# A change to a kernel

A Trainium2 kernel in Tile for eight cores. Each change is traced through the code before it is run; then its result is given, and at the end why.

## The inputs

From the reference program:

~~~python
kernel_name = 'mk_xattn_ffn_d1_seqx_r4_77a25b'
~~~

The reference program's inputs, by name, type and shape, before any split over the cores:

~~~text
x: bfloat16 [4, 1024, 256]
ctx_1024: bfloat16 [4, 154, 256]
L0_xattn_ln_m_g: bfloat16 [256]
L0_xattn_ln_m_b: bfloat16 [256]
L0_xattn_ln_l_g: bfloat16 [256]
L0_xattn_ln_l_b: bfloat16 [256]
L0_xattn_Wq: bfloat16 [256, 1024]
L0_xattn_Wkv: bfloat16 [256, 2048]
L0_xattn_Wout: bfloat16 [1024, 256]
L0_ffn_Wg: bfloat16 [256, 8]
L0_ffn_bg: bfloat16 [8]
L0_ffn_W1: bfloat16 [8, 256, 1024]
L0_ffn_b1: bfloat16 [8, 1024]
L0_ffn_W2: bfloat16 [8, 1024, 256]
L0_ffn_b2: bfloat16 [8, 256]
~~~

## The kernel

This version passes the check below.

~~~python
from contextlib import ExitStack
from concourse import mybir, bass
from concourse.replica_groups import get_cc_xor_peer_info
F32 = mybir.dt.float32
BF = mybir.dt.bfloat16
I32 = mybir.dt.int32
AF = mybir.ActivationFunctionType
ALU = mybir.AluOpType
AX = mybir.AxisListType
R_MAX, R_MIN = 1e25, 1e-30
def input_shard_spec():
    return {
        "x": (("core_a", "core_b"), None, None),
        "ctx_1024": (("core_a", "core_b"), None, None),
    }
def exact(tc, ins, xown, gbf, idn, wg, bgr, pri, w1, w2, b1f, fin):
    nc = tc.nc
    x, ctx = ins["x"], ins["ctx_1024"]
    EPS = 1e-5
    KS = [128] * 9 + [26]
    with (
        tc.sbuf_pool(name="ec", bufs=1) as cp,
        tc.sbuf_pool(name="ew", bufs=1) as wp,
        tc.psum_pool(name="es", bufs=1) as ps,
        tc.psum_pool(name="eg", bufs=2) as pg,
    ):
        src = cp.tile([128, 10, 256], BF, name="src")
        nc.vector.memset(src[:, 9, :], 0.0)
        nc.sync.dma_start(out=src[:, 0:8, :], in_=x[0].rearrange("(t p) d -> p t d", p=128))
        nc.sync.dma_start(out=src[:, 8, :], in_=ctx[0, 0:128, :])
        nc.sync.dma_start(out=src[0:26, 9, :], in_=ctx[0, 128:154, :])
        wq = cp.tile([128, 2, 1024], BF, name="wq")
        nc.sync.dma_start(out=wq[:], in_=ins["L0_xattn_Wq"].rearrange("(k p) n -> p k n", p=128))
        wkv = cp.tile([128, 2, 2048], BF, name="wkv")
        nc.sync.dma_start(out=wkv[:], in_=ins["L0_xattn_Wkv"].rearrange("(k p) n -> p k n", p=128))
        wo = cp.tile([128, 8, 256], BF, name="wo")
        nc.sync.dma_start(out=wo[:], in_=ins["L0_xattn_Wout"].rearrange("(j p) n -> p j n", p=128))
        b2 = cp.tile([8, 256], BF, name="b2")
        nc.sync.dma_start(out=b2[:], in_=ins["L0_ffn_b2"][:, :])
        def norms(n, get, dst, a, b, nm):
            mv = cp.tile([128, n, 2], F32, name=nm + "v")
            r = cp.tile([128, n], F32, name=nm + "r")
            for t in range(n):
                st = wp.tile([128, 6], F32, name="st")
                nc.vector.bn_stats(out=st[:], in_=get(t))
                nc.vector.bn_aggr(out=mv[:, t, :], in_=st[:])
            nc.gpsimd.tensor_scalar(out=r[:], in0=mv[:, :, 1], scalar1=a, scalar2=b, op0=ALU.mult, op1=ALU.add)
            nc.scalar.activation(r[:], r[:], AF.Sqrt)
            nc.vector.reciprocal(r[:], r[:])
            for t in range(n):
                nc.gpsimd.tensor_scalar(out=dst[:, t, :], in0=get(t), scalar1=mv[:, t, 0:1], scalar2=r[:, t:t + 1], op0=ALU.subtract, op1=ALU.mult)
        latT = cp.tile([128, 2, 1280], BF, name="latT")
        ownT = cp.tile([128, 2, 512], BF, name="ownT")
        xh = cp.tile([128, 12, 256], BF, name="xh")
        ch = cp.tile([128, 2, 256], BF, name="ch")
        norms(12, lambda t: src[:, t, :] if t < 8 else xown[:, t - 8, :], xh, 1.0 + EPS, EPS * EPS, "nx")
        norms(2, lambda t: src[:, 8 + t, :], ch, 1.0, EPS, "nc")
        for t in range(14):
            hat = xh[:, t, :] if t < 12 else ch[:, t - 12, :]
            dst, c0 = (ownT, (t - 8) * 128) if 8 <= t < 12 else (latT, (t if t < 8 else t - 4) * 128)
            g = pg.tile([128, 2, 128], BF, name="g")
            gi = 0 if t < 12 else 2
            for k in range(2):
                nc.tensor.transpose(g[:, k, :], hat[:, k * 128:(k + 1) * 128], idn[:])
                nc.scalar.activation(dst[:, k, c0:c0 + 128], g[:, k, :], AF.Identity, bias=gbf[:, gi + 1, k:k + 1], scale=gbf[:, gi, k:k + 1])
        OT = cp.tile([128, 8, 512], BF, name="OT")
        for j in range(8):
            KT = wp.tile([128, 1178], BF, name="KT")
            QT = wp.tile([128, 512], BF, name="QT")
            V = wp.tile([128, 10, 128], BF, name="V")
            for c0, n in ((0, 512), (512, 512), (1024, 154)):
                g = pg.tile([128, 512], F32, name="g")
                for k in range(2):
                    nc.tensor.matmul(g[:, 0:n], wkv[:, k, j * 128:(j + 1) * 128], latT[:, k, c0:c0 + n], start=(k == 0), stop=(k == 1))
                nc.scalar.copy(KT[:, c0:c0 + n], g[:, 0:n])
            g = pg.tile([128, 512], F32, name="g")
            for k in range(2):
                nc.tensor.matmul(g[:], wq[:, k, j * 128:(j + 1) * 128], ownT[:, k, :], start=(k == 0), stop=(k == 1))
            nc.scalar.copy(QT[:], g[:])
            for t0, n in ((0, 4), (4, 4), (8, 2)):
                g = pg.tile([128, 4, 128], F32, name="g")
                for t in range(n):
                    for k in range(2):
                        nc.tensor.matmul(g[:, t, :], latT[:, k, (t0 + t) * 128:(t0 + t + 1) * 128], wkv[:, k, 1024 + j * 128:1024 + (j + 1) * 128], start=(k == 0), stop=(k == 1))
                nc.scalar.copy(V[:, t0:t0 + n, :], g[:, 0:n, :])
            Or = wp.tile([128, 4, 2, 64], F32, name="Or")
            sm = wp.tile([128, 4, 2, 1], F32, name="sm")
            for i in range(2):
                hs = slice(64 * i, 64 * i + 64)
                for q in range(4):
                    S = ps.tile([128, 1178], F32, name="S")
                    for c0, n in ((0, 512), (512, 512), (1024, 154)):
                        nc.tensor.matmul(S[:, c0:c0 + n], QT[hs, q * 128:(q + 1) * 128], KT[hs, c0:c0 + n], start=True, stop=True)
                    Sb = wp.tile([128, 1178], F32, name="Sb", bufs=1)
                    nc.scalar.copy(Sb[:], S[:])
                    m = wp.tile([128, 1], F32, name="m")
                    nc.vector.reduce_max(m[:], Sb[:], axis=AX.X)
                    nc.gpsimd.tensor_scalar(out=m[:], in0=m[:], scalar1=-0.125, scalar2=None, op0=ALU.mult)
                    P = wp.tile([128, 1178], BF, name="P")
                    nc.scalar.activation(P[:], Sb[:], AF.Exp, bias=m[:], scale=0.125, accum_out=sm[:, q, i, :])
                    T = ps.tile([128, 10, 128], BF, name="T")
                    PT = wp.tile([128, 10, 128], BF, name="PT")
                    for t in range(10):
                        nc.tensor.transpose(T[0:KS[t], t, :], P[:, t * 128:t * 128 + KS[t]], idn[:])
                    nc.scalar.copy(PT[:, 0:9, :], T[:, 0:9, :])
                    nc.scalar.copy(PT[0:26, 9, :], T[0:26, 9, :])
                    O = ps.tile([128, 64], F32, name="O")
                    for t in range(10):
                        nc.tensor.matmul(O[:], PT[0:KS[t], t, :], V[0:KS[t], t, hs], start=(t == 0), stop=(t == 9))
                    nc.scalar.copy(Or[:, q, i, :], O[:])
            On = wp.tile([128, 4, 2, 64], BF, name="On")
            nc.vector.reciprocal(sm[:], sm[:])
            nc.gpsimd.tensor_tensor(On[:], Or[:], sm[:].to_broadcast([128, 4, 2, 64]), op=ALU.mult)
            g = pg.tile([128, 512], BF, name="g")
            for q in range(4):
                nc.tensor.transpose(g[:, q * 128:(q + 1) * 128], On[:, q].rearrange("p a b -> p (a b)"), idn[:])
            nc.scalar.copy(OT[:, j, :], g[:])
        x1 = cp.tile([128, 4, 256], F32, name="x1")
        def add(q, g, scale):
            y = wp.tile([128, 256], F32, name="y")
            nc.scalar.activation(y[:], g[:], AF.Copy, scale=scale)
            nc.gpsimd.tensor_tensor(x1[:, q, :], y[:], x1[:, q, :], op=ALU.add)
        nc.gpsimd.tensor_copy(x1[:], xown[:])
        for q in range(4):
            g = pg.tile([128, 256], F32, name="g")
            for j in range(8):
                nc.tensor.matmul(g[:], OT[:, j, q * 128:(q + 1) * 128], wo[:, j, :], start=(j == 0), stop=(j == 7))
            add(q, g, 1.0)
        xn = cp.tile([128, 4, 256], BF, name="xn")
        norms(4, lambda t: x1[:, t, :], xn, 1.0, EPS, "nz")
        xnT = cp.tile([128, 2, 512], BF, name="xnT")
        for k in range(2):
            g = pg.tile([128, 512], BF, name="g")
            for t in range(4):
                nc.tensor.transpose(g[:, t * 128:(t + 1) * 128], xn[:, t, k * 128:(k + 1) * 128], idn[:])
            nc.scalar.copy(xnT[:, k, :], g[:])
        ones = cp.tile([1, 128], BF, name="ones")
        nc.vector.memset(ones[:], 1.0)
        g = pg.tile([128, 4, 8], F32, name="g")
        for t in range(4):
            nc.tensor.matmul(g[:, t, :], ones[:], bgr[:], start=True, stop=False)
            for k in range(2):
                nc.tensor.matmul(g[:, t, :], xnT[:, k, t * 128:(t + 1) * 128], wg[:, k, :], start=False, stop=(k == 1))
        mx = cp.tile([128, 4, 1], F32, name="mx")
        lg = cp.tile([128, 4, 8], F32, name="lg")
        oh = cp.tile([128, 4, 8], F32, name="oh")
        ex = cp.tile([128, 4, 8], F32, name="ex")
        wt = cp.tile([128, 4, 1], F32, name="wt")
        nc.vector.reduce_max(mx[:], g[:], axis=AX.X)
        nc.vector.tensor_tensor(lg[:], g[:], mx[:].to_broadcast([128, 4, 8]), op=ALU.subtract)
        nc.scalar.activation(ex[:], lg[:], AF.Exp)
        nc.vector.reduce_sum(wt[:], ex[:], axis=AX.X)
        nc.vector.reciprocal(wt[:], wt[:])
        nc.vector.scalar_tensor_tensor(out=oh[:], in0=lg[:], scalar=0.0, in1=pri[:], op0=ALU.is_ge, op1=ALU.mult)
        nc.vector.reduce_max(mx[:], oh[:], axis=AX.X)
        nc.vector.tensor_tensor(oh[:], pri[:], mx[:].to_broadcast([128, 4, 8]), op=ALU.is_equal)
        ohb = cp.tile([128, 4, 8], BF, name="ohb")
        nc.vector.tensor_copy(ohb[:], oh[:])
        nc.vector.tensor_tensor(oh[:], oh[:], wt[:].to_broadcast([128, 4, 8]), op=ALU.mult)
        g = pg.tile([8, 512], BF, name="g")
        for t in range(4):
            nc.tensor.transpose(g[0:8, t * 128:(t + 1) * 128], ohb[:, t, :], idn[:])
        ohT = cp.tile([8, 512], BF, name="ohT")
        nc.vector.tensor_copy(ohT[:], g[:])
        for q in range(4):
            g = pg.tile([128, 256], F32, name="g")
            nc.tensor.matmul(g[:], ohT[:, q * 128:(q + 1) * 128], b2[:], start=True, stop=True)
            add(q, g, wt[:, q, :])
        for e in range(8):
            hT = wp.tile([128, 8, 512], BF, name="hT")
            for c in range(8):
                g = pg.tile([128, 512], F32, name="g")
                for k in range(2):
                    nc.tensor.matmul(g[:], w1[:, e, k, c * 128:(c + 1) * 128], xnT[:, k, :], start=(k == 0), stop=(k == 1))
                nc.scalar.activation(hT[:, c, :], g[:], AF.Silu, bias=b1f[:, e, c:c + 1])
            for q in range(4):
                g = pg.tile([128, 256], F32, name="g")
                for c in range(8):
                    nc.tensor.matmul(g[:], hT[:, c, q * 128:(q + 1) * 128], w2[:, e, c, :], start=(c == 0), stop=(c == 7))
                add(q, g, oh[:, q, e:e + 1])
        nc.gpsimd.tensor_copy(fin[:], x1[:])
def kernel(tc, ins, outs):
    nc = tc.nc
    out = outs[0][:, :, :].flatten_outer_dims()
    x, ctx = ins["x"], ins["ctx_1024"]
    with (
        tc.sbuf_pool(name="const", bufs=1) as cp,
        tc.sbuf_pool(name="work", bufs=2) as wp,
        ExitStack() as att,
    ):
        ppool = att.enter_context(tc.sbuf_pool(name="pp", bufs=4))
        ap = att.enter_context(tc.sbuf_pool(name="ap", bufs=1))
        ps = att.enter_context(tc.psum_pool(name="ps", bufs=2))
        po = att.enter_context(tc.psum_pool(name="po", bufs=1))
        pg = att.enter_context(tc.psum_pool(name="pg", bufs=2))
        def load(eng, shape, src, nm, pool=None):
            t = (pool or cp).tile(shape, BF, name=nm)
            eng.dma_start(out=t[:], in_=src)
            return t
        xs = ap.tile([128, 8, 256], BF, name="xs")
        for g in range(2):
            nc.sync.dma_start(out=xs[:, g * 4:g * 4 + 4, :], in_=x[0, g * 512:(g + 1) * 512, :].rearrange("(t p) d -> p t d", p=128))
        one = cp.tile([128, 1], F32, name="one")
        nc.vector.memset(one[:], 1.0)
        dmy = cp.tile([128, 1], F32, name="dmy")
        gb = cp.tile([128, 4, 2], BF, name="gb")
        cs = ap.tile([128, 2, 256], BF, name="cs")
        nc.scalar.dma_start(out=cs[:, 0, :], in_=ctx[0, 0:128, :])
        nc.scalar.dma_start(out=cs[0:26, 1, :], in_=ctx[0, 128:154, :])
        nc.scalar.preload_act_table_set("natural_log_exp_and_others")
        nc.scalar.activation(dmy[:], one[:], AF.Exp)
        for i, nm in enumerate(("ln_l_g", "ln_l_b", "ln_m_g", "ln_m_b")):
            eng = nc.sync if i < 2 else nc.scalar
            eng.dma_start(out=gb[:, i, :], in_=ins["L0_xattn_" + nm].rearrange("(k p) -> p k", p=128))
        pid = nc.sync.partition_id()
        own0 = nc.sync.snap((pid % 2) * 512)
        wkv = ins["L0_xattn_Wkv"].rearrange("(k p) n -> p k n", p=128)
        wk = load(nc.sync, [128, 2, 512], wkv[:, :, bass.ds(own0, 512)], "wk", ap)
        wq = load(nc.sync, [128, 2, 512], ins["L0_xattn_Wq"].rearrange("(k p) n -> p k n", p=128)[:, :, bass.ds(own0, 512)], "wq", ap)
        wv = load(nc.sync, [128, 2, 512], wkv[:, :, bass.ds(nc.sync.snap(own0 + 1024), 512)], "wv", ap)
        xown = load(nc.sync, [128, 4, 256], x[0, bass.ds(own0, 512), :].rearrange("(t p) d -> p t d", p=128), "xown")
        wo = load(nc.sync, [128, 4, 256], ins["L0_xattn_Wout"][bass.ds(own0, 512), :].rearrange("(j p) n -> p j n", p=128), "wo")
        wg = load(nc.sync, [128, 2, 8], ins["L0_ffn_Wg"].rearrange("(k p) n -> p k n", p=128), "wg")
        bgr = load(nc.sync, [1, 8], ins["L0_ffn_bg"][None, :], "bgr")
        b2 = load(nc.sync, [128, 8, 2], ins["L0_ffn_b2"].rearrange("e (c p) -> p e c", p=128), "b2")
        b1 = load(nc.sync, [128, 8, 8], ins["L0_ffn_b1"].rearrange("e (c p) -> p e c", p=128), "b1")
        b1z = cp.tile([128, 1024], BF, name="b1z")
        nc.gpsimd.memset(b1z[:], 0.0)
        nc.sync.dma_start(out=b1z[0:8, :], in_=ins["L0_ffn_b1"][:, :])
        b1f = cp.tile([128, 8, 8], F32, name="b1f")
        b2f = cp.tile([128, 8, 2], F32, name="b2f")
        w1 = cp.tile([128, 8, 2, 1024], BF, name="w1")
        w2 = cp.tile([128, 8, 8, 256], BF, name="w2")
        for e in range(8):
            nc.sync.dma_start(out=w1[:, e, :, :], in_=ins["L0_ffn_W1"][e].rearrange("(k p) n -> p k n", p=128))
            nc.sync.dma_start(out=w2[:, e, :, :], in_=ins["L0_ffn_W2"][e].rearrange("(k p) n -> p k n", p=128))
        EPS = 1e-5
        wz = cp.tile([128, 512], BF, name="wz")
        nc.vector.memset(wz[:], 0.0)
        def warm(pool, name, n, rhs=None, lhsT=None):
            z = pool.tile([128, 512], F32, name=name)
            lhsT = wz[:, 0:128] if lhsT is None else lhsT
            for _ in range(n):
                nc.tensor.matmul(z[0:lhsT.shape[1], :], lhsT, wz[:] if rhs is None else rhs, start=True, stop=True)
        warm(pg, "g", 12)
        idn = cp.tile([128, 128], BF, name="idn")
        nc.gpsimd.memset(idn[:], 0.0)
        nc.gpsimd.affine_select(out=idn[:], in_=idn[:], pattern=[[-1, 128]], compare_op=ALU.not_equal, fill=1.0, base=0, channel_multiplier=1)
        allf = cp.tile([128, 4, 8, 256], BF, name="allf")
        latT = ap.tile([128, 2, 1184], BF, name="latT")
        nc.gpsimd.memset(latT[:, :, 1178:1184], 0.0)
        V = ap.tile([128, 9, 8, 65], BF, name="V")
        Vt = ap.tile([128, 2, 2, 65], BF, name="Vt")
        mv = cp.tile([128, 10, 2], F32, name="mv")
        nc.vector.memset(mv[:, 8:10, :], 1.0)
        sd = cp.tile([128, 10], F32, name="sd")
        rs = cp.tile([128, 10], F32, name="rs")
        nmx = cp.tile([128, 10], F32, name="nmx")
        xh = ap.tile([128, 10, 256], BF, name="xh")
        gbf = cp.tile([128, 4, 2], F32, name="gbf")
        XA, XB = 1.0 + EPS, EPS * EPS
        eps = cp.tile([128, 2], F32, name="eps")
        nc.vector.memset(eps[:, 0:1], EPS)
        nc.vector.memset(eps[:, 1:2], XB)
        def lnT(t0, n, col, gi, parts):
            for t in range(t0, t0 + n):
                p = parts[t - t0]
                src = xs[:, t, :] if t < 8 else cs[0:p, t - 8, :]
                if t in (1, 5):
                    nc.scalar.activation(xh[0:p, t, :], src, AF.Identity, bias=nmx[0:p, t:t + 1], scale=rs[0:p, t:t + 1])
                    continue
                nc.vector.tensor_scalar(out=xh[0:p, t, :], in0=src, scalar1=mv[0:p, t, 0:1], scalar2=rs[0:p, t:t + 1], op0=ALU.subtract, op1=ALU.mult)
            w = sum(parts)
            tp = pg.tile([128, 2, 512], BF, name="g")
            for k in range(2):
                c = 0
                for t in range(t0, t0 + n):
                    p = parts[t - t0]
                    nc.tensor.transpose(tp[:, k, c:c + p], xh[0:p, t, k * 128:(k + 1) * 128], idn[0:p, 0:p])
                    c += p
            if t0 < 8:
                nc.scalar.activation(latT[:, 0, col:col + w], tp[:, 0, 0:w], AF.Identity, bias=gbf[:, gi + 1, 0:1], scale=gbf[:, gi, 0:1])
            for k in range(t0 < 8, 2):
                nc.vector.tensor_scalar(out=latT[:, k, col:col + w], in0=tp[:, k, 0:w], scalar1=gbf[:, gi, k:k + 1], scalar2=gbf[:, gi + 1, k:k + 1], op0=ALU.mult, op1=ALU.add)
        plan = {}
        def at(b, j, t, fn, *a):
            plan.setdefault((b, j, t), []).append(lambda: fn(*a))
        QT = [ap.tile([128, 2, 512], BF, name=f"QT{j}") for j in range(4)]
        KT = [ap.tile([128, 1184], BF, name=f"KT{j}") for j in range(4)]
        KP = []
        def kproj(j, c0, n, ev=None):
            g = pg.tile([128, 512], F32, name="g")
            for k in range(2):
                nc.tensor.matmul(g[:, 0:n], wk[:, k, j * 128:(j + 1) * 128], latT[:, k, c0:c0 + n], start=(k == 0), stop=(k == 1))
            if ev == 3:
                KP.append(g)
            elif ev is None:
                nc.vector.tensor_copy(KT[j][:, c0:c0 + n], g[:, 0:n])
            else:
                nc.scalar.copy(KT[j][:, c0:c0 + n], g[:, 0:n])
        def qproj(j, b):
            g = pg.tile([128, 512], F32, name="g")
            for k in range(2):
                nc.tensor.matmul(g[:], wq[:, k, j * 128:(j + 1) * 128], latT[:, k, bass.ds(own_pe if b else oth_pe, 512)], start=(k == 0), stop=(k == 1))
            nc.vector.tensor_copy(QT[j][:, b, :], g[:])
        def vproj(j, t0, n):
            g = pg.tile([128, 2, 128], F32, name="g")
            for t in range(n):
                for k in range(2):
                    nc.tensor.matmul(g[:, t, :], latT[:, k, (t0 + t) * 128:(t0 + t) * 128 + 128], wv[:, k, j * 128:(j + 1) * 128], start=(k == 0), stop=(k == 1))
            nc.vector.tensor_copy(V[:, t0:t0 + n, 2 * j:2 * j + 2, 0:64], g[:, 0:n, :].rearrange("p t (a b) -> p t a b", a=2))
        def vtail(h):
            g = pg.tile([128, 128], F32, name="g")
            for c in range(4):
                j = 2 * h + c // 2
                for k in range(2):
                    nc.tensor.matmul(g[32 * c:32 * c + 32, :], latT[:, k, 1152:1184], wv[:, k, j * 128:(j + 1) * 128], start=(k == 0), stop=(k == 1), skip_group_check=True, tile_position=(0, 32 * c))
            nc.vector.tensor_copy(Vt[:, h, :, 0:64], g[:].rearrange("p (a b) -> p a b", a=2))
        def hat(t):
            if t in (1, 5):
                nc.scalar.activation(xh[:, t, :], xs[:, t, :], AF.Identity, bias=nmx[:, t:t + 1], scale=rs[:, t:t + 1])
            else:
                nc.vector.tensor_scalar(out=xh[:, t, :], in0=xs[:, t, :], scalar1=mv[:, t, 0:1], scalar2=rs[:, t:t + 1], op0=ALU.subtract, op1=ALU.mult)
        def xT(g):
            tp = [ps.tile([128, 512], BF, name="S") for _ in range(2)]
            for t in (0, 2, 1, 3):
                for k in range(2):
                    nc.tensor.transpose(tp[k][:, t * 128:(t + 1) * 128], xh[:, g * 4 + t, k * 128:(k + 1) * 128], idn[:])
            return tp
        def evT(g, tp, k):
            dst = latT[:, k, g * 512:(g + 1) * 512]
            if k:
                nc.vector.tensor_scalar(out=dst, in0=tp[1][:], scalar1=gbf[:, 0, 1:2], scalar2=gbf[:, 1, 1:2], op0=ALU.mult, op1=ALU.add)
            else:
                nc.scalar.activation(dst, tp[0][:], AF.Identity, bias=gbf[:, 1, 0:1], scale=gbf[:, 0, 0:1])
        def rstd(c0, n):
            x = c0 < 8
            nc.scalar.activation(sd[:, c0:c0 + n], mv[:, c0:c0 + n, 1], AF.Ln, scale=XA if x else 1.0, bias=eps[:, 1:2] if x else eps[:, 0:1])
            nc.scalar.activation(rs[:, c0:c0 + n], sd[:, c0:c0 + n], AF.Exp, scale=-0.5)
        def rmean(c0, n):
            nc.vector.scalar_tensor_tensor(out=nmx[:, c0:c0 + n], in0=mv[:, c0:c0 + n, 0], scalar=-1.0, in1=rs[:, c0:c0 + n], op0=ALU.mult, op1=ALU.mult)
        def vfirst(t):
            z = pg.tile([128, 8, 64], F32, name="g")
            for k in range(2):
                nc.tensor.matmul(z[:], latT[:, k, t * 128:(t + 1) * 128], wv[:, k, :], start=(k == 0), stop=(k == 1))
            if t:
                nc.vector.tensor_copy(V[:, t, :, 0:64], z[:])
            else:
                nc.scalar.copy(V[:, t, :, 0:64], z[:])
        order = ExitStack()
        order.enter_context(tc.manual_schedule(engines={mybir.EngineType.PE, mybir.EngineType.DVE, mybir.EngineType.Activation}))
        ST = {}
        def bs(t):
            ST[t] = wp.tile([128, 6], F32, name="st", bufs=4)
            p = 26 if t == 9 else 128
            nc.vector.bn_stats(out=ST[t][0:p, :], in_=xs[:, t, :] if t < 8 else cs[0:p, t - 8, :])
        def ba(t):
            p = 26 if t == 9 else 128
            nc.vector.bn_aggr(out=mv[0:p, t, :], in_=ST[t][0:p, :])
        bs(0)
        for t in range(1, 5):
            bs(t)
            ba(t - 1)
        rstd(0, 4)
        nc.vector.tensor_copy(gbf[:], gb[:])
        bs(5)
        ba(4)
        rmean(0, 4)
        for t in (0, 1, 2, 3):
            hat(t)
        tp0 = xT(0)
        own_pe = nc.tensor.snap(nc.tensor.partition_id() % 2 * 512)
        oth_pe = nc.tensor.snap(512 - own_pe)
        oth_q = [oth_pe, nc.tensor.snap(oth_pe + 256)]
        evT(0, tp0, 0)
        bs(6)
        ba(5)
        evT(0, tp0, 1)
        bs(7)
        ba(6)
        ba(7)
        kproj(0, 0, 512, 3)
        rstd(4, 4)
        rmean(4, 4)
        for t in (5, 4, 6, 7):
            hat(t)
        vfirst(0)
        tp1 = xT(1)
        warm(pg, "g", 3)
        bs(8)
        bs(9)
        evT(1, tp1, 0)
        evT(1, tp1, 1)
        nc.scalar.copy(KT[0][:, 0:512], KP[0][:])
        qh = [po.tile([128, 256], F32, name=f"O{i}") for i in range(2)]
        for i in range(2):
            for k in range(2):
                nc.tensor.matmul(qh[i][:], wq[:, k, 0:128], latT[:, k, bass.ds(oth_q[i], 256)], start=(k == 0), stop=(k == 1))
        ba(8)
        ba(9)
        nc.vector.tensor_copy(QT[0][:, 0, 0:256], qh[0][:])
        nc.scalar.copy(QT[0][:, 0, 256:512], qh[1][:])
        rstd(8, 2)
        at(0, 0, 1, vfirst, 3)
        at(0, 0, 1, lnT, 8, 2, 1024, 2, [128, 26])
        nc.gpsimd.memset(V[:, :, :, 64:65], 1.0)
        nc.gpsimd.memset(Vt[:, :, :, 64:65], 1.0)
        nc.gpsimd.tensor_copy(b1f[:], b1[:])
        nc.gpsimd.tensor_copy(b2f[:], b2[:])
        pri = cp.tile([128, 4, 8], F32, name="pri")
        for e in range(8):
            nc.gpsimd.memset(pri[:, :, e:e + 1], float(8 - e))
        onb = cp.tile([128, 128], BF, name="onb")
        nc.gpsimd.memset(onb[:], 1.0)
        tri = cp.tile([128, 128], BF, name="tri")
        nc.gpsimd.memset(tri[:], 1.0)
        nc.gpsimd.affine_select(out=tri[:], in_=tri[:], pattern=[[1, 128]], compare_op=ALU.is_gt, fill=0.0, base=0, channel_multiplier=-1)
        iof = cp.tile([128, 512], mybir.dt.float16, name="iof")
        nc.gpsimd.iota(iof[:], pattern=[[1, 512]], base=0, channel_multiplier=0, allow_small_or_imprecise_dtypes=True)
        xsT = cp.tile([128, 2, 1024], BF, name="xsT")
        nc.gpsimd.memset(xsT[:, :, 512:1024], 0.0)
        ye = [cp.tile([128, 2, 512], BF, name=f"ye{i}") for i in range(2)]
        for i in range(2):
            nc.gpsimd.memset(ye[i][:], 0.0)
        OT = [[ap.tile([128, 512], BF, name=f"OT{b}{j}") for j in range(4)] for b in range(2)]
        send = ap.tile([128, 1028], BF, name="send")
        sendp = send[:, 0:1024].rearrange("p (t d) -> p t d", t=4)
        recv = ap.tile([128, 1028], BF, name="recv")
        recvp = recv[:, 0:1024].rearrange("p (t d) -> p t d", t=4)
        R = cp.tile([128, 2, 8, 4], F32, name="R")
        lim = cp.tile([128, 2, 2], F32, name="lim")
        x1 = cp.tile([128, 4, 256], F32, name="x1")
        def finT(b, j, On):
            g = pg.tile([128, 512], BF, name="g")
            for q in range(4):
                nc.tensor.transpose(g[:, q * 128:(q + 1) * 128], On[:, q, :], idn[:])
            nc.vector.tensor_copy(OT[b][j][:], g[:])
        def wout(b, hf, js, fn):
            g = pg.tile([128, 2, 256], F32, name="g")
            for qq in range(2):
                q = hf * 2 + qq
                for j in js:
                    nc.tensor.matmul(g[:, qq, :], OT[b][j][:, q * 128:(q + 1) * 128], wo[:, j, :], start=(j == js[0]), stop=(j == js[-1]))
            fn(slice(hf * 2, hf * 2 + 2), g)
        part = ap.tile([128, 4, 256], F32, name="part")
        def to_part(hs, g):
            nc.vector.tensor_copy(part[:, hs, :], g[:])
        def to_send(hs, g):
            nc.vector.tensor_tensor(sendp[:, hs, :], g[:], part[:, hs, :], op=ALU.add)
        W = []
        def pre(hf):
            if not hf:
                W.extend([pg.tile([128, 2, 256], F32, name="g") for _ in range(2)])
            for qq in range(2):
                q = hf * 2 + qq
                nc.tensor.matmul(W[hf][:, qq, :], idn[:], xown[:, q, :], start=(qq == 0), stop=False, skip_group_check=True)
                for j in range(3):
                    nc.tensor.matmul(W[hf][:, qq, :], OT[1][j][:, q * 128:(q + 1) * 128], wo[:, j, :], start=False, stop=False, skip_group_check=True)
        def limits(b):
            v = R[:, b].rearrange("p a b -> p (a b)")
            nc.vector.tensor_reduce(out=lim[:, b, 0:1], in_=v, axis=AX.X, op=ALU.max)
            nc.vector.tensor_reduce(out=lim[:, b, 1:2], in_=v, axis=AX.X, op=ALU.min)
        cb = cp.tile([128, 2, 4, 8], F32, name="cb")
        def gate_rows():
            g = pg.tile([128, 2, 4, 8], F32, name="g")
            for k in range(2):
                nc.tensor.matmul(g[:, 0], onb[:], wg[:, k:k + 1, :].to_broadcast([128, 4, 8]), start=(k == 0), stop=(k == 1))
            nc.tensor.matmul(g[:, 1], onb[0:1, :], bgr[:].unsqueeze(1).to_broadcast([1, 4, 8]), start=True, stop=True)
            nc.vector.tensor_copy(cb[:], g[:])
        def exchange():
            limits(0)
            nc.vector.memset(send[:, 1026:1028], 0.0)
            nc.vector.tensor_copy(send[:, 1024:1026], lim[:, 0, :])
            with tc.collective(replica_groups=[list(range(8))], shared_outs=[recv[:]], sems=1) as cc:
                for arm in tc.SwitchCoreId([mybir.EngineType.Pool]):
                    to = get_cc_xor_peer_info(arm.logical, 1, node_id_4=arm.node_id_4)
                    cc.remote_dma(recv[:], send[:], remote_sem=cc.sems[0], pid=to.peer_pid, routing_id=to.peer_routing_id, dma_engine_mask=to.peer_dma_mask)
                    back = get_cc_xor_peer_info(arm.logical ^ 1, 1, node_id_4=arm.node_id_4)
                    cc.wait_inc(cc.sems[0], back.peer_dma_mask.bit_count(), acquire=[recv[:]])
        vgroups = [(4, 2), (6, 2), (8, 1)]
        for n, (t0, w) in enumerate(vgroups):
            at(0, 0, 2 * n + 1, vproj, 0, t0, w)
        at(0, 0, 2, kproj, 0, 1024, 160)
        at(0, 0, 3, kproj, 1, 1024, 160)
        at(0, 0, 4, qproj, 0, 1)
        at(0, 0, 5, qproj, 1, 0)
        at(0, 0, 6, qproj, 1, 1)
        at(0, 0, 7, vtail, 0)
        for j in range(1, 4):
            for n, (t0, w) in enumerate(vgroups):
                at(1, j - 1, n + 4, vproj, j, t0, w)
            at(1, j - 1, 0, kproj, j, 512, 512)
        at(1, 0, 2, kproj, 1, 0, 512)
        at(0, 1, 2, qproj, 2, 0)
        at(0, 1, 4, kproj, 2, 1024, 160)
        at(0, 1, 5, qproj, 2, 1)
        at(0, 1, 7, kproj, 2, 0, 512)
        at(0, 2, 2, qproj, 3, 0)
        at(0, 2, 3, kproj, 3, 1024, 160)
        at(0, 2, 5, qproj, 3, 1)
        at(0, 2, 6, vtail, 1)
        at(0, 2, 8, kproj, 3, 0, 512)
        for hf in range(2):
            at(0, 3, 3 + 3 * hf, wout, 0, hf, [0, 1, 2], to_part)
            at(1, 3, 2, wout, 0, hf, [3], to_send)
            at(1, 3, 4 + 2 * hf, pre, hf)
        at(1, 3, 2, exchange)
        at(0, 3, 7, gate_rows)
        units = []
        for j in range(4):
            for b in range(2):
                units += [(b, j, t) for t in range(9)]
                if j % 2 == 0 and b == 0:
                    units.append((b, j, 9))
        St, Pt, Oa = {}, {}, {}
        def emit_s(u):
            b, j, t = u
            S = ps.tile([128, 2, 512], F32, name="S")
            St[u] = S
            if t < 9:
                for i in range(2):
                    nc.tensor.matmul(S[:, i, :], KT[j][64 * i:64 * i + 64, t * 128:t * 128 + 128], QT[j][64 * i:64 * i + 64, b, :], start=True, stop=True)
            else:
                for c in range(4):
                    jj, bb = j + c // 2, c % 2
                    for i in range(2):
                        nc.tensor.matmul(S[32 * c:32 * c + 32, i, :], KT[jj][64 * i:64 * i + 64, 1152:1184], QT[jj][64 * i:64 * i + 64, bb, :], start=True, stop=True, skip_group_check=True, tile_position=(64 * i, 32 * c))
        def av(b, j, t, P):
            O = Oa[(b, j)]
            c = 2 * (j % 2) + b
            for i in range(2):
                for q in range(4):
                    if t < 9:
                        nc.tensor.matmul(O[i][:, q, :], P[:, i, q * 128:(q + 1) * 128], V[:, t, 2 * j + i, :], start=(t == 0 and q == 0), stop=False, skip_group_check=True)
                    else:
                        nc.tensor.matmul(O[i][:, q, :], P[32 * c:32 * c + 26, i, q * 128:(q + 1) * 128], Vt[32 * c:32 * c + 26, j // 2, i, :], start=False, stop=(q == 3), skip_group_check=True, tile_position=(32 * c, 0))
        vfirst(1)
        emit_s(units[0])
        emit_s(units[1])
        kproj(0, 512, 512)
        order.close()
        vfirst(2)
        for n, u in enumerate(units):
            b, j, t = u
            if t < 9:
                P = ppool.tile([128, 2, 512], BF, name="P")
            else:
                P = wp.tile([128, 2, 512], BF, name="Pt")
                Pt[j // 2] = P
            nc.scalar.activation(P[:], St[u][:], AF.Exp, scale=0.125)
            if n + 2 < len(units):
                emit_s(units[n + 2])
            if t == 0:
                Oa[(b, j)] = [po.tile([128, 4, 65], F32, name=f"O{i}") for i in range(2)]
            if t == 0 and n:
                late = P
            elif t < 9:
                if t == 1 and n > 1:
                    av(b, j, 0, late)
                av(b, j, t, P)
            if (t == 8 and (j % 2 or b)) or t == 9:
                av(b, j, 9, Pt[j // 2])
                O = Oa[(b, j)]
                On = wp.tile([128, 4, 128], BF, name="On")
                if (b, j) == (1, 3):
                    break
                for i in range(2):
                    r = R[:, b, 2 * j + i, :].unsqueeze(2)
                    nc.vector.reciprocal(r, O[i][:, :, 64:65])
                    nc.vector.tensor_tensor(On[:, :, i * 64:(i + 1) * 64], O[i][:, :, 0:64], r.to_broadcast([128, 4, 64]), op=ALU.mult)
                nb, nj = (1, j) if b == 0 else (0, j + 1)
                plan.setdefault((nb, nj, 1), []).insert(0, lambda b=b, j=j, On=On: finT(b, j, On))
            for fn in plan.get(u, []):
                fn()
        mv2 = cp.tile([128, 4, 2], F32, name="mv2")
        sd2 = cp.tile([128, 4, 1], F32, name="sd2")
        lnv = cp.tile([128, 4, 1], F32, name="lnv")
        r2 = cp.tile([128, 4, 1], F32, name="r2")
        nm2 = cp.tile([128, 4, 1], F32, name="nm2")
        x1b = cp.tile([128, 4, 256], BF, name="x1b")
        xn = cp.tile([128, 4, 256], BF, name="xn")
        xT2 = cp.tile([128, 2, 2, 256], BF, name="xT2")
        mc = cp.tile([128, 4, 8], F32, name="mc")
        off = cp.tile([128, 4, 8], F32, name="off")
        lg = cp.tile([128, 4, 8], F32, name="lg")
        mx = cp.tile([128, 4, 1], F32, name="mx")
        oh = cp.tile([128, 4, 8], F32, name="oh")
        el = cp.tile([128, 4, 8], F32, name="el")
        ex = cp.tile([128, 4, 8], F32, name="ex")
        mp8 = cp.tile([128, 4, 1], F32, name="mp8")
        ohl = cp.tile([128, 4, 2, 8], BF, name="ohl")
        cs2 = cp.tile([128, 4, 8], F32, name="cs2")
        pos = cp.tile([128, 4, 1], F32, name="pos")
        G = cp.tile([128, 4, 512], BF, name="G")
        ci = cp.tile([1, 16], I32, name="ci")
        out_hi = cp.tile([128, 2], F32, name="out_hi")
        out_lo = cp.tile([128, 2], F32, name="out_lo")
        badv = cp.tile([128, 2], BF, name="badv")
        bad = cp.tile([1, 1], I32, name="bad")
        nbs = cp.tile([1, 1], F32, name="nbs")
        se = cp.tile([128, 4, 1], F32, name="se")
        wt = cp.tile([128, 4, 1], F32, name="wt")
        with tc.manual_schedule(engines={mybir.EngineType.PE, mybir.EngineType.DVE, mybir.EngineType.Activation}):
            for i in range(2):
                nc.vector.reciprocal(R[:, 1, 6 + i, :].unsqueeze(2), O[i][:, :, 64:65])
            nc.vector.tensor_tensor(On[:, :, 0:64], O[0][:, :, 0:64], R[:, 1, 6, :].unsqueeze(2).to_broadcast([128, 4, 64]), op=ALU.mult)
            for q in (0, 2):
                nc.vector.tensor_tensor(On[:, q:q + 2, 64:128], O[1][:, q:q + 2, 0:64], R[:, 1, 7, q:q + 2].unsqueeze(2).to_broadcast([128, 2, 64]), op=ALU.mult)
            tr = [ps.tile([128, 256], BF, name="S") for _ in range(2)]
            for q in range(4):
                nc.tensor.transpose(tr[q // 2][:, q % 2 * 128:q % 2 * 128 + 128], On[:, q, :], idn[:])
            nc.vector.tensor_copy(OT[1][3][:, 0:256], tr[0][:])
            nc.scalar.copy(OT[1][3][:, 256:512], tr[1][:])
            for q in range(4):
                nc.tensor.matmul(W[q // 2][:, q % 2, :], idn[:], recvp[:, q, :], start=False, stop=False, skip_group_check=True)
            for q in range(4):
                nc.tensor.matmul(W[q // 2][:, q % 2, :], OT[1][3][:, q * 128:(q + 1) * 128], wo[:, 3, :], start=False, stop=(q % 2 == 1), skip_group_check=True)
            warm(po, "O0", 3)
            st2 = [wp.tile([128, 6], F32, name="st", bufs=4) for _ in range(4)]
            def bs2(t):
                nc.vector.bn_stats(out=st2[t][:], in_=W[t // 2][:, t % 2, :])
            def ba2(t):
                nc.vector.bn_aggr(out=mv2[:, t, :], in_=st2[t][:])
            bs2(0)
            bs2(1)
            ba2(0)
            nc.scalar.copy(x1b[:, 2:4, :], W[1][:])
            nc.scalar.copy(x1b[:, 0:2, :], W[0][:])
            bs2(2)
            ba2(1)
            bs2(3)
            ba2(2)
            ba2(3)
            tg = {}
            for hf in (1, 0):
                tg[hf] = ps.tile([128, 2, 256], BF, name="S")
                for k in range(2):
                    for q in range(2):
                        nc.tensor.transpose(tg[hf][:, k, q * 128:(q + 1) * 128], x1b[:, hf * 2 + q, k * 128:(k + 1) * 128], idn[:])
            nc.scalar.copy(xT2[:, 1], tg[1][:])
            nc.scalar.activation(lnv[:], mv2[:, :, 1:2], AF.Ln, bias=eps[:, 0:1])
            nc.scalar.activation(r2[:], lnv[:], AF.Exp, scale=-0.5)
            nc.scalar.activation(sd2[:], lnv[:], AF.Exp, scale=0.5)
            nc.vector.tensor_tensor(mc[:], cb[:, 0], mv2[:, :, 0:1].to_broadcast([128, 4, 8]), op=ALU.mult)
            nc.vector.scalar_tensor_tensor(out=nm2[:], in0=mv2[:, :, 0:1], scalar=-1.0, in1=r2[:], op0=ALU.mult, op1=ALU.mult)
            nc.vector.tensor_copy(xT2[:, 0], tg[0][:])
            warm(po, "O0", 1)
            lgp = po.tile([128, 4, 8], F32, name="O1")
            for t in (2, 3, 0, 1):
                for k in range(2):
                    nc.tensor.matmul(lgp[:, t, :], xT2[:, t // 2, k, t % 2 * 128:t % 2 * 128 + 128], wg[:, k, :], start=(k == 0), stop=(k == 1))
            warm(po, "O0", 5)
            nc.scalar.copy(x1[:, 0:2, :], W[0][:])
            for t in (2, 3):
                nc.scalar.activation(xn[:, t, :], W[1][:, t - 2, :], AF.Identity, bias=nm2[:, t, :], scale=r2[:, t, :])
            nc.scalar.copy(x1[:, 2:4, :], W[1][:])
            nc.vector.tensor_tensor(off[:], cb[:, 1], sd2[:].to_broadcast([128, 4, 8]), op=ALU.mult)
            nc.vector.tensor_tensor(off[:], off[:], mc[:], op=ALU.subtract)
            for t in range(2):
                nc.gpsimd.tensor_scalar(out=xn[:, t, :], in0=x1[:, t, :], scalar1=mv2[:, t, 0:1], scalar2=r2[:, t, :], op0=ALU.subtract, op1=ALU.mult)
            nc.vector.tensor_tensor(lg[:], lgp[:], off[:], op=ALU.add)
            nc.vector.reduce_max(mx[:], lg[:], axis=AX.X)
            nc.vector.tensor_tensor(lg[:], lg[:], mx[:].to_broadcast([128, 4, 8]), op=ALU.subtract)
            nc.vector.scalar_tensor_tensor(out=oh[:], in0=lg[:], scalar=0.0, in1=pri[:], op0=ALU.is_ge, op1=ALU.mult)
            nc.vector.tensor_tensor(el[:], lg[:], r2[:].to_broadcast([128, 4, 8]), op=ALU.mult)
            nc.vector.reduce_max(mp8[:], oh[:], axis=AX.X)
            nc.scalar.activation(ex[:], el[:], AF.Exp)
            nc.scalar.activation(dmy[:], ex[:, 0, 0:1], AF.Silu)
            nc.vector.tensor_tensor(ohl[:, :, 0, :], pri[:], mp8[:].to_broadcast([128, 4, 8]), op=ALU.is_equal)
            nc.vector.tensor_tensor(ohl[:, :, 1, :], pri[:], mp8[:].to_broadcast([128, 4, 8]), op=ALU.is_lt)
            cum = ps.tile([128, 4, 8], F32, name="S")
            nc.tensor.matmul(cum[:], tri[:], ohl[:, :, 0, :], start=True, stop=False, skip_group_check=True)
            for t in range(3):
                nc.tensor.matmul(cum[:, t + 1:4, :], onb[:], ohl[:, t, 0:1, :].to_broadcast([128, 3 - t, 8]), start=False, stop=False, skip_group_check=True)
            for t in range(4):
                nc.tensor.matmul(cum[:], onb[:], ohl[:, t, 1:2, :].to_broadcast([128, 4, 8]), start=False, stop=(t == 3), skip_group_check=True)
            cnt = ps.tile([1, 16], F32, name="S")
            for t in range(4):
                nc.tensor.matmul(cnt[:], onb[:, 0:1], ohl[:, t, :, :].rearrange("p a b -> p (a b)"), start=(t == 0), stop=(t == 3))
            warm(po, "O0", 2)
            nc.vector.tensor_tensor(cs2[:], ohl[:, :, 0, :], cum[:], op=ALU.mult)
            nc.vector.tensor_scalar(out=ci[:, 0:8], in0=cnt[:, 0:8], scalar1=64.0, scalar2=None, op0=ALU.max)
            nc.vector.reduce_sum(pos[:], cs2[:], axis=AX.X)
            nc.vector.tensor_copy(ci[:, 8:16], cnt[:, 8:16])
            for t in range(4):
                nc.vector.tensor_scalar(out=G[:, t, :], in0=iof[:], scalar1=pos[:, t, :], scalar2=None, op0=ALU.is_equal)
            limits(1)
            nc.vector.tensor_copy(lim[:, 0, :], recv[:, 1024:1026])
            nc.vector.tensor_scalar(out=out_hi[:], in0=lim[:, :, 0], scalar1=R_MAX, scalar2=None, op0=ALU.is_gt)
            nc.vector.tensor_scalar(out=out_lo[:], in0=lim[:, :, 1], scalar1=R_MIN, scalar2=None, op0=ALU.is_lt)
            nc.vector.tensor_tensor(badv[:], out_hi[:], out_lo[:], op=ALU.add)
            gk = ps.tile([128, 512], F32, name="S")
            for t in range(4):
                nc.tensor.matmul(gk[:], xn[:, t, 0:128], G[:, t, :], start=(t == 0), stop=(t == 3))
            nc.scalar.copy(xsT[:, 0, 0:512], gk[:])
            gh = [ps.tile([128, 256], F32, name="S"), po.tile([128, 256], F32, name="O0")]
            for c in range(2):
                for t in range(4):
                    nc.tensor.matmul(gh[c][:], xn[:, t, 128:256], G[:, t, c * 256:(c + 1) * 256], start=(t == 0), stop=(t == 3))
            nbad = po.tile([1, 2], F32, name="O1")
            nc.tensor.matmul(nbad[:], onb[:, 0:1], badv[:], start=True, stop=True)
            nc.vector.tensor_copy(xsT[:, 1, 0:256], gh[0][:])
            nc.scalar.copy(xsT[:, 1, 256:512], gh[1][:])
            nc.vector.reduce_sum(se[:], ex[:], axis=AX.X)
            nc.vector.reciprocal(wt[:], se[:])
            nc.vector.reduce_sum(nbs[:], nbad[:], axis=AX.X)
            nc.vector.tensor_copy(bad[:], nbs[:])
        WHY = "a count of 0/1 rows over this core's 512 tokens lies in [0, 512]"
        def regs(eng, c0, lo):
            return nc.values_load_multi_w_load_instructions(ci[0:1, c0:c0 + 8], engines=[eng], min_val=lo, max_val=512, skip_runtime_bounds_check_because=WHY)[1]
        n_pe = regs(mybir.EngineType.PE, 0, 64)
        n_act = regs(mybir.EngineType.Activation, 0, 64)
        n_dve = regs(mybir.EngineType.DVE, 0, 64)
        s_pool = regs(mybir.EngineType.Pool, 8, 0)
        s_dve = regs(mybir.EngineType.DVE, 8, 0)
        att.close()
        mo = att.enter_context(tc.sbuf_pool(name="mo", bufs=1))
        mp = att.enter_context(tc.sbuf_pool(name="mp", bufs=2))
        hp = att.enter_context(tc.psum_pool(name="hp", bufs=2))
        yp = att.enter_context(tc.psum_pool(name="yp", bufs=1))
        gp = att.enter_context(tc.psum_pool(name="gp", bufs=2))
        yT = mo.tile([128, 2, 1024], BF, name="yT")
        GT = mo.tile([128, 4, 512], BF, name="GT")
        for e in range(0, 8, 4):
            four = range(e, e + 4)
            nc.tensor.move_shape([nc.tensor.shape_register(i) for i in four], [[(1, n_pe[i])] for i in four])
            nc.tensor.move_shape([nc.tensor.shape_register(8 + i) for i in four], [[(0, n_pe[i])] for i in four])
            nc.scalar.move_shape([nc.scalar.shape_register(i) for i in four], [[(1, n_act[i]), (512, 2)] for i in four])
            nc.vector.move_shape([nc.vector.shape_register(i) for i in four], [[(1, n_dve[i])] for i in four])
        def ffn1(e):
            if e:
                xe = mp.tile([128, 2, 512], BF, name="xe", bufs=3)
                if e == 1:
                    nc.vector.tensor_copy(xe[:], xsT[:, :, bass.ds(s_dve[e], 512)])
                else:
                    nc.gpsimd.tensor_copy(xe[:], xsT[:, :, bass.ds(s_pool[e], 512)])
            else:
                xe = xsT[:, :, 0:512]
            rp, rb, ra = nc.tensor.shape_register(e), nc.tensor.shape_register(8 + e), nc.scalar.shape_register(e)
            hT = mp.tile([128, 8, 512], BF, name="hT")
            def up(c0):
                for c in range(c0, c0 + 4, 2):
                    g = hp.tile([128, 2, 512], F32, name="h")
                    for cc in range(2):
                        cols = slice((c + cc) * 128, (c + cc + 1) * 128)
                        for k in range(2):
                            nc.tensor.matmul(g[:, cc, :].shape_from_register(rp), w1[:, e, k, cols], xe[:, k, :].shape_from_register(rp), start=(k == 0), stop=False)
                        nc.tensor.matmul(g[:, cc, :].shape_from_register(rp), b1z[:, cols], idn[:, e:e + 1].to_broadcast([128, 512]).shape_from_register(rb), start=False, stop=True)
                    nc.scalar.activation(hT[:, c:c + 2, :].shape_from_register(ra), g[:].shape_from_register(ra), AF.Silu)
            return hT, rp, up
        def ffn2(e, hT, rp):
            rv = nc.vector.shape_register(e)
            for k in range(2):
                y = yp.tile([128, 512], F32, name=f"y{k}")
                for c in range(8):
                    nc.tensor.matmul(y[:].shape_from_register(rp), w2[:, e, c, k * 128:(k + 1) * 128], hT[:, c, :].shape_from_register(rp), start=(c == 0), stop=(c == 7))
                nc.vector.tensor_scalar(out=ye[e % 2][:, k, :].shape_from_register(rv), in0=y[:].shape_from_register(rv), scalar1=b2f[:, e, k:k + 1], scalar2=None, op0=ALU.add)
            nc.vector.tensor_copy(yT[:, :, bass.ds(s_dve[e], 512)], ye[e % 2][:])
            if e < 4:
                g = gp.tile([128, 512], BF, name="gt")
                for t in range(4):
                    nc.tensor.transpose(g[:, t * 128:(t + 1) * 128], G[:, t, e * 128:(e + 1) * 128], idn[:])
                nc.vector.tensor_copy(GT[:, e, :], g[:])
        nxt = ffn1(0)
        nxt[2](0)
        nxt[2](4)
        for e in range(8):
            cur = nxt
            if e < 7:
                nxt = ffn1(e + 1)
                nxt[2](0)
            ffn2(e, *cur[:2])
            if e < 7:
                nxt[2](4)
        warm(yp, "y0", 1, rhs=ye[1][:, 1, :])
        ys = mo.tile([128, 4, 256], BF, name="ys")
        for hf in range(2):
            g = gp.tile([128, 2, 2, 128], BF, name="gt")
            for q in range(2):
                for k in range(2):
                    c0 = (hf * 2 + q) * 128
                    nc.tensor.transpose(g[:, q, k, :], yT[:, k, c0:c0 + 128], idn[:])
            if hf:
                nc.vector.tensor_copy(ys[:, hf * 2:hf * 2 + 2, :], g[:].rearrange("p a b c -> p a (b c)"))
            else:
                nc.scalar.copy(ys[:, hf * 2:hf * 2 + 2, :], g[:].rearrange("p a b c -> p a (b c)"))
        fin = cp.tile([128, 4, 256], BF, name="fin")
        warm(yp, "y1", 2, rhs=yT[:, 1, 0:512])
        for t in range(4):
            g = (gp if t % 2 else hp).tile([128, 256], F32, name="gt" if t % 2 else "h")
            for q in range(4):
                nc.tensor.matmul(g[:], GT[:, q, t * 128:(t + 1) * 128], ys[:, q, :], start=(q == 0), stop=(q == 3))
            nc.vector.scalar_tensor_tensor(out=fin[:, t, :], in0=g[:], scalar=wt[:, t, :], in1=x1[:, t, :], op0=ALU.mult, op1=ALU.add)
        att.close()
        nbad_r = nc.values_load(bad[0:1, 0:1], min_val=0, max_val=512, skip_runtime_bounds_check_because="a sum of 0/1/2 over 256 values lies in [0, 512]")
        with tc.collective(replica_groups=[list(range(8))], shared_outs=[allf[:]], sems=4, stream="gather") as cc:
            with tc.If(nbad_r > 0):
                exact(tc, ins, xown, gbf, idn, wg, bgr, pri, w1, w2, b1f, fin)
            for arm in tc.SwitchCoreId([mybir.EngineType.Pool, mybir.EngineType.SP]):
                rank = arm.logical % 8
                if rank == 0:
                    cc.wait_entry_barrier(synchronizes=[allf[:]])
                    n = sum(get_cc_xor_peer_info(arm.logical + r, r, node_id_4=arm.node_id_4).peer_dma_mask.bit_count() for r in range(1, 8))
                    for t in range(4):
                        nc.sync.dma_start(out=out[t * 128:(t + 1) * 128, :], in_=fin[:, t, :])
                        cc.wait_inc(cc.sems[t], n, acquire=[allf[:, t]])
                        nc.sync.dma_start(out=out.rearrange("(r t p) d -> t p r d", t=4, p=128)[t][:, 1:8, :], in_=allf[:, t, 1:8])
                else:
                    to = get_cc_xor_peer_info(arm.logical, rank, node_id_4=arm.node_id_4)
                    for t in range(4):
                        cc.remote_dma(allf[:, t, rank], fin[:, t, :], remote_sem=cc.sems[t], pid=to.peer_pid, routing_id=to.peer_routing_id, dma_engine_mask=to.peer_dma_mask)
~~~

## The check

Each version is built for the chip and then run in the instruction-level simulator with its race detector on. The run must end, and the outputs must be finite and agree with the reference within bounds. A version can fail by a data race, a semaphore race, a deadlock, NaN or inf, wrong values, a read of memory that it has not written, or a refusal by the build. The simulator fills memory that was never written with NaN and refuses most reads of bytes that still belong to an earlier tile. Tile gives a tile its slot at its first write; tiles of one tag take their slots in the order in which the code first writes them, while other ready work may be reordered; a deadlock over slots is found when the kernel is built. The race detector takes semaphore waits and drains, with what follows from them, as order. Queue order serves between TensorE's matmuls and transposes, except in the row-tile case below; on another engine it does not order a compute instruction's write after an earlier compute instruction's read, whatever the distance. It also counts as data races, when nothing orders them, two engines on one PSUM bank and 32-partition quadrant, reads included; two matmuls from different row tiles of one tiling mode into one bank and quadrant; and two Pool instructions in which different Q7 cores both read or both write the same 16 partitions, the cores being counted from each operand's start partition. A wait on an engine's compute instruction covers its earlier compute instructions. Most reads of SBUF or PSUM bytes last written under another tensor's name are refused, padding included.

## Change 1, to the kernel above

~~~diff
--- before.py
+++ after.py
@@ -402,7 +402,7 @@
         nc.scalar.copy(QT[0][:, 0, 256:512], qh[1][:])
         rstd(8, 2)
         at(0, 0, 1, vfirst, 3)
-        at(0, 0, 1, lnT, 8, 2, 1024, 2, [128, 26])
+        at(0, 0, 3, lnT, 8, 2, 1024, 2, [128, 26])
         nc.gpsimd.memset(V[:, :, :, 64:65], 1.0)
         nc.gpsimd.memset(Vt[:, :, :, 64:65], 1.0)
         nc.gpsimd.tensor_copy(b1f[:], b1[:])
@@ -479,9 +479,9 @@
                     cc.wait_inc(cc.sems[0], back.peer_dma_mask.bit_count(), acquire=[recv[:]])
         vgroups = [(4, 2), (6, 2), (8, 1)]
         for n, (t0, w) in enumerate(vgroups):
-            at(0, 0, 2 * n + 1, vproj, 0, t0, w)
-        at(0, 0, 2, kproj, 0, 1024, 160)
-        at(0, 0, 3, kproj, 1, 1024, 160)
+            at(0, 0, (2, 5, 7)[n], vproj, 0, t0, w)
+        at(0, 0, 3, kproj, 0, 1024, 160)
+        at(0, 0, 4, kproj, 1, 1024, 160)
         at(0, 0, 4, qproj, 0, 1)
         at(0, 0, 5, qproj, 1, 0)
         at(0, 0, 6, qproj, 1, 1)
~~~

### Trace

1. The hunks:
 - Hunk 1 moves `lnT, 8, 2, 1024, 2, [128, 26]` from key (0,0,1) to (0,0,3). It touches `xh[:, 8:10]`, one `pg` slot (tag g) and `latT[:, :, 1024:1178]`.
 - Hunk 2 moves the three `vproj` calls of j=0 from keys 1, 3, 5 to 2, 5, 7. It touches `V[:, 4:9, 0:2, 0:64]` and g slots.
 - Hunk 2 also moves `kproj(0, 1024, 160)` from 2 to 3 and `kproj(1, 1024, 160)` from 3 to 4, touching `KT[0]` and `KT[1]` columns 1024:1184. Shapes, tags and semaphores are not altered.

2. The loop. At index n the order is: exp of `St[u]`, `emit_s(units[n + 2])`, `av(b, j, t, P)`, then `plan.get(u, [])`. For n=0..9 the units are (0,0,n); (0,0,9) exists since j=0, b=0. A callback at key t therefore precedes `emit_s` of unit t+3 and `av` of t+1.

3. Are the callbacks within one key ordered correctly? `at` appends, and registration follows the code. The `lnT` line comes before the `vgroups` loop, and that before the `kproj` lines.
 - Key 1: `vfirst(3)`.
 - Key 2: `vproj(0,4,2)`.
 - Key 3: `lnT`, then `kproj(0,1024,160)`.
 - Key 4: `kproj(1,1024,160)`, `qproj(0,1)`.
 - Key 5: `vproj(0,6,2)`, `qproj(1,0)`.
 - Key 6: `qproj(1,1)`.
 - Key 7: `vproj(0,8,1)`, `vtail(0)`.
 The front insertion of `finT` uses (1,0,1) or later, so it displaces none of these.

4. Who reads `latT` columns 1024:1184 first? `lnT` writes 1024:1178 at key 3, and `nc.gpsimd.memset(latT[:, :, 1178:1184], 0.0)` covers the rest. The first reader is `kproj(0, 1024, 160)`, second at key 3. After it come `kproj(1, ...)` at 4, `vproj(0, 8, 1)` (columns 1024:1152) and `vtail(0)` (1152:1184) at 7. `vproj(0,4,2)` at key 2 reads only columns 512:768, written by `evT(1, ...)`; `vproj(0,6,2)` reads 768:1024. `qproj` reads within 0:1024. No reader precedes the write.

5. Does `KT` arrive in time? Unit (0,0,8) reads `KT[0]` 1024:1152 and is emitted at n=6; the write is at n=3. Unit (0,0,9), emitted at n=7, reads columns 1152:1184 of `KT[0]` (key 3) and `KT[1]` (key 4), with `QT[0]` b=1 (key 4), `QT[1]` b=0 (key 5) and b=1 (key 6). The last of these is one trip ahead. Middle trip n=3 emits unit 5, `KT[0]` 640:768, from `kproj(0, 512, 512)` before the loop. For j=1, (0,1,t) comes after n=18, well past key 4.

6. Does `V` arrive in time, given that `av` runs before the callbacks of its own trip? `av` t=3 at n=3 needs `vfirst(3)`, key 1. t=4 at n=4 and t=5 at n=5 need key 2. t=6 at n=6 needs key 5, the trip before. t=8 at n=8 needs key 7, again the trip before. `av` t=9 at n=9 needs `Vt` from key 7. Column 64 comes from the gpsimd memsets, untouched. The margins of one trip are enough, because dependencies follow traced order; Tile supplies the semaphores.

7. Inputs of the delayed `lnT`: `mv`, `rs` columns 8:10 come from `ba(8)`, `ba(9)`, `rstd(8, 2)` before the loop. `xs`/`cs` are not overwritten, and `xh[:, 8:10]` has no other writer. Its t=8,9 take the `nc.vector.tensor_scalar` arm, so `nmx` is not needed. The second hat reads only partitions 0:26, which `cs[0:26, 1, :]` filled.

8. Can the g slots deadlock? `pg` has two. Each moved callback fills one g and evacuates it on VectorE within itself, holding none across callbacks. `lnT` needs DVE hats before its transposes, and those depend on earlier data only. `KP[0]` was released by the `nc.scalar.copy` before the loop. `order.close()` precedes the loop, so no manual order pins the moved work. No cycle appears.

9. PSUM. The 26-row transpose and the 128-row one both start at row 0 and write disjoint columns of one `tp`; the other banks in flight (S, O) are separate tiles. The Trainium skill's PSUM page says any two engines on one bank and quadrant collide; here each g is read by DVE after its writes, a tracked dependency, and slot reuse waits for the release. `stop=(k == 1)` in `vproj` closes column block t before `start=(k == 0)` opens t+1, so clearing the bits harms no open sum.

10. Weighing: this is only a delay of producers, with every consumer still behind. The riskiest access is `av(0,0,6)` reading `V[:, 6]` one trip after its write, closed by the callbacks of n=5 being traced before n=6; `emit_s` of (0,0,9) is closed by keys 3 to 6. The forecast is a pass.

Verdict before the run: it passes the check (chance of passing: 96 in 100).

### Result

The version passed the check.

## Why change 1 passed

A near version read memory that it had not written, or went out of bounds:

~~~text
concourse.bass_interp.WorkerFailure: Worker process crashed during simulation: 1 (exit code 1), 2 (exit code 1), 3 (exit code 1), 4 (exit code 1), 5 (exit code 1), 6 (exit code 1), 7 (exit code 1), 8 (exit code 1)
Worker 1 raised RuntimeError: Attempt to read data for sbuf tensor QT1_210 (id: 39) accessed memory that's uninitialized
(The other workers' errors are in this exception's `raised`, and on stderr.)
~~~

From that version to this one:

~~~diff
--- before.py
+++ after.py
@@ -480,11 +480,11 @@
         vgroups = [(4, 2), (6, 2), (8, 1)]
         for n, (t0, w) in enumerate(vgroups):
-            at(0, 0, (2, 4, 6)[n], vproj, 0, t0, w)
-        at(0, 0, 4, kproj, 0, 1024, 160)
-        at(0, 0, 5, qproj, 0, 1)
-        at(0, 0, 6, kproj, 1, 1024, 160)
-        at(0, 0, 6, qproj, 1, 0)
-        at(0, 0, 7, qproj, 1, 1)
-        at(0, 0, 8, vtail, 0)
+            at(0, 0, (2, 5, 7)[n], vproj, 0, t0, w)
+        at(0, 0, 3, kproj, 0, 1024, 160)
+        at(0, 0, 4, kproj, 1, 1024, 160)
+        at(0, 0, 4, qproj, 0, 1)
+        at(0, 0, 5, qproj, 1, 0)
+        at(0, 0, 6, qproj, 1, 1)
+        at(0, 0, 7, vtail, 0)
         for j in range(1, 4):
             for n, (t0, w) in enumerate(vgroups):
~~~

The tightest place is `emit_s` of unit (0,0,9). It reads `QT[jj][..., bb, :]` and `KT[jj][..., 1152:1184]` for `jj` 0 and 1. The loop calls `emit_s(units[n + 2])` before `for fn in plan.get(u, [])`, so this unit is emitted in trip n=7 ahead of key 7's callbacks. Every producer must stand at key 6 or earlier.

Here the last one, `at(0, 0, 6, qproj, 1, 1)`, is at key 6; `kproj(1, 1024, 160)` and `qproj(0, 1)` are at 4, `qproj(1, 0)` at 5.

The near version had `at(0, 0, 7, qproj, 1, 1)`. The read of `QT[1][:, 1, :]` was then traced before its write, so no dependency could hold it back. The message, uninitialized `QT1_210`, names that tensor; the half is inferred from the code, since `qproj(1, 0)` at key 6 was in time. Its later `vtail` at 8 would still have preceded `av` in trip 9.

`V` has its own limit: `av` of t needs a key below t. `vproj` at 2, 5 and 7 serves t=4, 6 and 8. `lnT` precedes `kproj(0, 1024, 160)` at key 3 because its `at` line comes first. The deciding rule is traced call order, read from the code; the message confirms it.

On a chip. No chip run of this version is shown, and a pass in the simulator leaves that open.

The trace in hindsight. The forecast was right. Step 5 decided it: it put unit (0,0,9) at n=7 and found `QT[1]` b=1 written at key 6, "one trip ahead". That is the line the near version broke. One slip in step 5: "(0,1,t) comes after n=18" is not the emission trip. Unit (0,1,0) has index 19, so its `emit_s` runs at n=17, still far past key 4. The other counts in steps 3, 5 and 6 hold on recounting. Step 10 ranked `av(0,0,6)` first, though its margin is the same single trip, and it also named the lines for (0,0,9). The pass closes step 8's slot question for this build.

To carry over. When callbacks are moved in a software-pipelined loop that emits scores two units ahead and before the trip's callbacks, check each producer against the trip that emits its reader, including tail units that read several heads' buffers.
